# A change to a kernel

A Trainium2 kernel in raw Bass. Each change is traced through the code before it is run; then its result is given, and at the end why.

## The inputs

From the reference program:

~~~python
kernel_name = 'mk_flamingo_gated_d1_seqx_r8_f135c0'
~~~

The reference program's inputs, by name, type and shape:

~~~text
x: float32 [4, 256, 256]
ctx_1024: float32 [4, 256, 128]
g_xattn: float32 [1]
g_ffn: float32 [1]
L0_xattn_in_proj_w: float32 [256, 128]
L0_xattn_conv_w: float32 [256, 4]
L0_xattn_conv_b: float32 [256]
L0_xattn_x_proj_w: float32 [40, 256]
L0_xattn_dt_proj_w: float32 [256, 8]
L0_xattn_dt_proj_b: float32 [256]
L0_xattn_A_log: float32 [256, 16]
L0_xattn_D: float32 [256]
L0_ffn_w_gate: float32 [256, 1024]
L0_ffn_w_up: float32 [256, 1024]
L0_ffn_w_down: float32 [1024, 256]
~~~

## The kernel

This version passes the check below. Parts that the changes do not touch are left out, as marked.

~~~python
from contextlib import ExitStack
import concourse.bass as bass
from concourse import mybir
B, L, D_CTX, D_IN, NS, DR, TAPS, HID = 4, 256, 128, 256, 16, 8, 4, 1024
P = 128
C = D_IN // P
ES = P // NS
GROUPS = D_IN // ES
UNITS = GROUPS // 2
QUADS = 4
SETS = GROUPS // C // QUADS
KB = D_IN // P
IC = HID // (4 * P)
EPS = 1e-5
N_DECAY = 6
N_STATE = 4
N_PROD = 6
SPREAD_AHEAD = 4
T, A, V, G = "tensor", "scalar", "vector", "gpsimd"
ALL = (T, A, V, G)
def order():
    steps = [(ALL, s) for s in (
        [("load",), ("masks",), ("taps",), ("project",), ("context", 0)] + [("conv", 0, q) for q in range(4)]
        + [("gate_in", 0), ("bc", 0), ("tables",), ("step_low", 0), ("step", 0), ("softplus", 0), ("delta", 0),
           ("halves", 0, 0), ("halves", 0, 1), ("context", 1), ("ahead",)])]
    at = {n: [] for n in range(B * UNITS)}
    late = []
    def put(n, engines, *step):
        (at[n] if n < B * UNITS else late).append((engines, step))
    for b in range(B):
        first = UNITS * b
        n = first - UNITS
        if b >= 1:
            if b >= 2:
                put(n - 2, ALL, "context", b)
# ... lines 36 to 43 left out
            put(n + 8, (G, V), "softplus", b)
            put(n + 9, (V, G), "delta", b)
            put(n + 10, (A, V), "halves", b, 0)
            put(n + 11, (A, V), "halves", b, 1)
        if b == 0:
            for i in range(4):
                put(i, (A, G), "split_up", i)
        n = first + UNITS
        put(first + 11, (V,), "finish", b, 0)
        if b < B - 1:
            put(n + 3, (V,), "finish", b, 1)
            put(n + 4, (T,), "residual", b)
            put(n + 5, (V, G), "residual", b)
            put(n + 6, (V,), "norm", b)
            put(n + 7, (T, A), "normed", b)
            put(n + 8, (V,), "normed", b)
            put(n + 8, (T,), "gate", b, 0)
            put(n + 9, (T,), "gate", b, 1)
            put(n + 10, (A,), "gate", b, 0)
            put(n + 10, (A,), "gate", b, 1)
            put(n + 10, (T, A), "gate", b, 2)
            put(n + 10, (T, A), "gate", b, 3)
            for i in range(4):
                put(n + 11 + i, (T,), "up", b, i)
                put(n + 12 + i, (V,), "up", b, i)
            for c in range(IC):
                k = n + 13 + 3 * c
                put(k, (A,), "compare", b, c)
                put(k + 1, (V,), "compare", b, c)
                put(k + 2, (T,), "wins", b, c, 0)
                put(k + 2 + (c == 0), (T,), "wins", b, c, 1)
                put(k + 3, (V,), "wins", b, c, 0)
                put(k + 3 + (c == 0), (V,), "wins", b, c, 1)
            for i in range(3):
                put(n + 20 + i, (T,), "down", b, i)
            put(n + 23, (V,), "down", b, 2)
            for i in range(3):
                put(n + 25 + 2 * i, (T,), "down", b, 3 + i)
            put(n + 30, (V,), "down", b, 5)
    for n in range(B * UNITS):
        steps.append((ALL, ("unit", n // UNITS, n % UNITS)))
        steps += at[n]
    last = B - 1
    steps += late[:8] + [(ALL, s) for s in [("flush",), ("finish", last, 1), ("residual", last), ("norm", last)]]
    late = late[8:]
    steps += late
    steps += [(ALL, s) for s in (
        [("normed", last)]
        + [("gate", last, i) for i in range(2)] + [("up", last, i) for i in range(2)] + [("compare", last, 0)]
        + [("gate", last, i) for i in range(2, 4)] + [("up", last, i) for i in range(2, 4)]
        + [("wins", last, 0, 0), ("wins", last, 0, 1), ("compare", last, 1)]
        + [("wins", last, 1, 0), ("wins", last, 1, 1)] + [("down", last, k) for k in range(6)])]
    return steps
def banks(steps):
    used, at, turn = [[], [], []], {}, 0
    for engines, s in steps:
        kind = s[0]
        if T not in engines:
            continue
        if kind in ("context", "bc", "step_low", "step") or (kind == "conv" and s[2] == 0):
            keys, bank = [s[:2] if kind == "conv" else s], 2
        elif kind == "project":
            keys, bank = [("project", i) for i in range(3)], 2
        elif kind in ("residual", "normed"):
            keys, bank = [s], 0
        elif kind in ("gate", "up", "wins"):
            keys, bank = [s], None
        elif kind == "taps":
            keys, bank = [("taps", i) for i in range(2)], None
        elif kind == "down" and s[2] % 3 == 0:
            keys, bank = [("down", s[1], s[2] // 3)], 1 + s[2] // 3
        else:
            continue
        for key in keys:
            n = bank
            if n is None:
                n, turn = turn, 1 - turn
            at[key] = (n, len(used[n]), used[n][-1] if used[n] else None)
            used[n].append(key)
    return at
def group(k, half):
    within = k % (UNITS // C)
    quad = 2 * (within % 2) + half
    return quad * SETS + within // 2, quad
def gated_block(nc, x, ctx_in, g_mix, g_ffn, in_w, conv_w, conv_b, xproj_w, step_w, step_b, a_log, skip,
                w_gate, w_up, w_down, out):
    F32, BF16, F32R = mybir.dt.float32, mybir.dt.bfloat16, mybir.dt.float32r
    ALU, ACT = mybir.AluOpType, mybir.ActivationFunctionType
    STEPS = order()
    BANK = banks(STEPS)
    with ExitStack() as stack:
        def sb(name, shape, dt=F32):
            return stack.enter_context(nc.sbuf_tensor(name, shape, dt))
        def sem(name):
            return stack.enter_context(nc.semaphore(name))
        x_sb = sb("x_sb", [P, B, C, L])
# ... lines 140 to 143 left out
        step_b_sb = sb("step_b_sb", [P, C])
        skip_sb = sb("skip_sb", [P, C])
        xproj_sb = sb("xproj_sb", [DR + 2 * NS, D_IN])
        step_w_sb = sb("step_w_sb", [P, C, DR])
        a_log_sb = sb("a_log_sb", [GROUPS, P])
        gains_sb = sb("gains_sb", [P, 2])
# ... lines 150 to 166 left out
        gains = sb("gains", [P, 2])
# ... lines 168 to 173 left out
        rstd = sb("rstd", [P, B, C])
        shift = sb("shift", [P, B, C])
        z_gate = sb("z_gate", [P, 2, C, L])
        u = sb("u", [P, 2, C, L])
        bc = sb("bc", [P, 2, 2, L])
        low = sb("low", [DR, 2, L])
        sp_abs = sb("sp_abs", [P, C, L])
        sp_exp = sb("sp_exp", [P, C, L])
        sp_pos = sb("sp_pos", [P, C, L])
        sp_ln = sb("sp_ln", [P, C, L])
        sp_back = sb("sp_back", [P, C, L])
        sp_lost = sb("sp_lost", [P, C, L])
        delta = sb("delta", [P, C, L])
        du = sb("du", [P, C, L])
# ... lines 188 to 207 left out
        dec_ps = [stack.enter_context(nc.psum_tensor(f"dec_ps{i}", [P, 2, L], F32)) for i in range(2)]
        drv_ps = [stack.enter_context(nc.psum_tensor(f"drv_ps{i}", [P, 2, L], F32)) for i in range(2)]
        y_ps = stack.enter_context(nc.psum_tensor("y_ps", [P, C, L], F32))
        work = [stack.enter_context(nc.psum_tensor(f"work{i}", [P, 2, L], F32)) for i in range(3)]
        ctx_loaded = [sem(f"ctx_loaded{b}") for b in range(B)]
        x_loaded = [sem(f"x_loaded{b}") for b in range(B)]
        taps_loaded, small_loaded = sem("taps_loaded"), sem("small_loaded")
        up_loaded, down_loaded = sem("up_loaded"), sem("down_loaded")
        stored = [sem(f"stored{i}") for i in range(4)]
        blank, masks_ready, pads_ready = sem("blank"), sem("masks_ready"), sem("pads_ready")
        masks_cast, diags_ready, taps_ready = sem("masks_cast"), sem("diags_ready"), sem("taps_ready")
        project_ready, a_raw, a_ready, gains_ready = sem("project_ready"), sem("a_raw"), sem("a_ready"), sem("gains_ready")
        hi_ready, lo_ready = sem("hi_ready"), sem("lo_ready")
        filled = [sem(f"filled{i}") for i in range(3)]
        ctx_turned = sem("ctx_turned")
        x_stats, x_moments, x_veps, x_rstd, x_shift = (sem(n) for n in ("x_stats", "x_moments", "x_veps", "x_rstd", "x_shift"))
        u_ready, z_ready, bc_ready, low_ready = (sem(n) for n in ("u_ready", "z_ready", "bc_ready", "low_ready"))
        abs_ready, pos_ready, exp_ready, ln_ready = (sem(n) for n in ("abs_ready", "pos_ready", "exp_ready", "ln_ready"))
        back_ready, lost_ready, sum_ready, delta_ready, du_ready = (
            sem(n) for n in ("back_ready", "lost_ready", "sum_ready", "delta_ready", "du_ready"))
        delta_hi, delta_lo, du_hi, du_lo = (sem(n) for n in ("delta_hi", "delta_lo", "du_hi", "du_lo"))
# ... lines 229 to 238 left out
        def steps_of(engine):
            return [step for engines, step in STEPS if engine in engines]
        def has(eng, key):
            n, before, _ = BANK[key]
            eng.wait_ge(filled[n], before + 1)
            return work[n]
        def last_read(key):
            kind, b = key[0], key[1]
            if kind == "wins":
                return kept_ready, 8 * b + 4 * key[2] + 2 * key[3] + 2
            return {
                "taps": lambda: (taps_ready, b + 1), "project": lambda: (project_ready, b + 1),
                "context": lambda: (ctx_turned, b + 1), "conv": lambda: (u_ready, b + 1),
                "bc": lambda: (bc_ready, b + 1), "step_low": lambda: (low_ready, b + 1),
                "step": lambda: (pos_ready, b + 1), "residual": lambda: (x2_ready, C * (b + 1)),
                "normed": lambda: (xnt_lo_ready, b + 1), "gate": lambda: (gate_ready, 4 * b + key[2] + 1),
                "up": lambda: (h_ready, 4 * b + key[2] + 1), "down": lambda: (result_ready, 2 * b + key[2] + 1),
            }[kind]()
        def index(b, k):
            return UNITS * b + k
        @block.sync
        def _(sp):
            sp.dma_start(in_w_sb[:], in_w.rearrange("(c p) d -> p c d", p=P)).then_inc(taps_loaded, 16)
            sp.dma_start(conv_w_sb[:], conv_w.rearrange("(c p) k -> p c k", p=P)).then_inc(taps_loaded, 16)
            sp.dma_start(ctx_sb[:, 0], ctx_in[0].rearrange("(c p) d -> p c d", p=P)).then_inc(ctx_loaded[0], 16)
            sp.dma_start(x_sb[:, 0], x[0].rearrange("(c p) d -> p c d", p=P)).then_inc(x_loaded[0], 16)
            for dst, src in ((conv_b_sb, conv_b), (step_b_sb, step_b), (skip_sb, skip)):
                sp.dma_start(dst[:], src.rearrange("(c p) -> p c", p=P), allow_slow_non_contiguous=True).then_inc(small_loaded, 16)
            sp.dma_start(xproj_sb[:], xproj_w).then_inc(small_loaded, 16)
            sp.dma_start(step_w_sb[:], step_w.rearrange("(c p) r -> p c r", p=P)).then_inc(small_loaded, 16)
            sp.dma_start(a_log_sb[:], a_log.rearrange("(g e) n -> g (e n)", e=ES)).then_inc(small_loaded, 16)
            sp.dma_start(gains_sb[:, 0:1], g_mix[None, :].broadcast_to([P, 1])).then_inc(small_loaded, 16)
            sp.dma_start(gains_sb[:, 1:2], g_ffn[None, :].broadcast_to([P, 1])).then_inc(small_loaded, 16)
            for b in range(1, B):
                sp.dma_start(ctx_sb[:, b], ctx_in[b].rearrange("(c p) d -> p c d", p=P)).then_inc(ctx_loaded[b], 16)
                sp.dma_start(x_sb[:, b], x[b].rearrange("(c p) d -> p c d", p=P)).then_inc(x_loaded[b], 16)
            sp.dma_start(up_raw[:, :, 0], w_gate.rearrange("(k p) i -> p k i", p=P)).then_inc(up_loaded, 16)
            sp.dma_start(up_raw[:, :, 1], w_up.rearrange("(k p) i -> p k i", p=P)).then_inc(up_loaded, 16)
            sp.dma_start(down_sb[:], w_down.rearrange("(c p j) n -> p c j n", p=P, j=4)).then_inc(down_loaded, 16)
            for b in range(B):
                for tt in range(2):
                    sp.wait_ge(result_ready, 2 * b + tt + 1)
                    sp.dma_start(out[b, tt * P:(tt + 1) * P], result[:, b % 2, tt]).then_inc(stored[2 * (b % 2) + tt], 16)
            for i in range(4):
                sp.wait_ge(stored[i], 16 * B // 2)
        @block.gpsimd
        def _(pool):
            for step in steps_of(G):
# ... lines 287 to 308 left out
                elif kind == "context":
                    pool.wait_ge(pads_ready, 2)
                    pool.wait_ge(x_veps, b + 1)
                    pool.tensor_tensor(rstd[:, b], veps[:, b], power[:], ALU.pow).then_inc(x_rstd, 1)
                elif kind == "split_up":
                    k, w = divmod(step[1], 2)
                    pool.wait_ge(hi_ready, step[1] + 1)
                    pool.tensor_tensor(up_lo[:, k, w], up_raw[:, k, w].rearrange("p (g j) -> p j g", j=4),
                                       up_hi[:, k, w].bitcast(F32), ALU.subtract).then_inc(lo_ready, 1)
                elif kind == "softplus":
                    pool.wait_ge(pos_ready, b + 1)
                    pool.wait_ge(ln_ready, b + 1)
                    if b:
                        pool.wait_ge(delta_ready, b)
                    pool.tensor_tensor(sp_abs[:], sp_pos[:], sp_ln[:], ALU.add).then_inc(sum_ready, 1)
                elif kind == "delta":
                    pool.wait_ge(delta_ready, b + 1)
                    if b:
                        pool.wait_ge(du_lo, 2 * b)
                    pool.tensor_tensor(du[:], delta[:], u[:, b % 2], ALU.mult).then_inc(du_ready, 1)
                elif kind == "unit":
                    n = index(*step[1:])
                    pool.wait_ge(scanned, n + 1)
                    pool.wait_ge(bc_ready, b + 1)
                    if n >= N_PROD:
                        pool.wait_ge(summed, (n - N_PROD) // 2 + 1)
                    pool.tensor_tensor(prod[:, n % N_PROD], state[:, n % N_STATE],
                                       bc[:, b % 2, 1:2].broadcast_to([P, 2, L]), ALU.mult).then_inc(prod_ready, 1)
                elif kind == "residual":
                    pool.wait_ge(s_veps, b + 1)
                    pool.tensor_tensor(rstd2[:, b], veps2[:, b], power[:], ALU.pow).then_inc(s_rstd, 1)
        @block.scalar
        def _(act):
# ... lines 342 to 353 left out
                last.then_inc(decay_ready, 1)
            for step in steps_of(A):
                kind, b = step[0], step[1] if len(step) > 1 else None
                if kind == "load":
                    act.preload_act_table_set("silu_and_others")
                elif kind == "masks":
                    act.wait_ge(small_loaded, 16 * 8)
                    act.activation(gains[:], gains_sb[:], ACT.Tanh).then_inc(gains_ready, 1)
                    act.wait_ge(masks_ready, 5)
                    act.activation(spread_r[:], spread_f[:], ACT.Copy).then_inc(masks_cast, 1)
                    act.activation(plus_b[:], ident[:], ACT.Copy).then_inc(masks_cast, 1)
                    act.activation(minus_b[:], ident[:], ACT.Copy, scale=-1.0).then_inc(masks_cast, 1)
                elif kind == "taps":
                    for i in range(2):
                        bank = has(act, ("taps", i))
                        act.activation(in_taps[:, 2 * i:2 * i + 2, :], bank[:], ACT.Copy).then_inc(taps_ready, 1)
                elif kind == "project":
                    act.wait_ge(project_ready, 2)
                    bank = has(act, ("project", 2))
                    act.activation(a_exp[:], bank[:, 0, 0:GROUPS], ACT.Copy).then_inc(project_ready, 1)
                elif kind == "context":
                    bank = has(act, step)
                    if b:
                        act.wait_ge(pads_ready, 1)
                    if b >= 2:
                        has(act, ("conv", b - 2))
                    act.activation(ctx_t[:, b % 2, TAPS - 1:], bank[:].rearrange("p a t -> p (a t)")[:, 0:L],
                                   ACT.Copy).then_inc(ctx_turned, 1)
                elif kind == "gate_in":
                    act.preload_act_table_set("silu_and_others")
                    bank = has(act, ("conv", b))
                    if b >= 2:
                        act.wait_ge(mixed_ready, C * (b - 1))
                    for c in range(C):
                        last = act.activation(u[:, b % 2, c], bank[:, c], ACT.Silu, bias=conv_b_sb[:, c:c + 1])
                    last.then_inc(u_ready, 1)
                    act.wait_ge(x_shift, b + 1)
                    for c in range(C):
                        last = act.activation(z_gate[:, b % 2, c], x_sb[:, b, c], ACT.Silu, bias=shift[:, b, c:c + 1],
                                              scale=rstd[:, b, c:c + 1])
                    last.then_inc(z_ready, 1)
                    act.preload_act_table_set("natural_log_exp_and_others")
                elif kind == "bc":
                    bank = has(act, step)
                    if b >= 2:
                        act.wait_ge(prod_ready, UNITS * (b - 1))
                    act.activation(bc[:, b % 2], bank[:], ACT.Copy).then_inc(bc_ready, 1)
                elif kind == "step_low":
                    bank = has(act, step)
                    act.activation(low[:, b % 2], bank[0:DR, 0], ACT.Copy).then_inc(low_ready, 1)
                elif kind == "softplus":
                    bank = has(act, ("step", b))
                    if b:
                        act.wait_ge(exp_ready, b)
                        act.wait_ge(sum_ready, b)
                        act.wait_ge(delta_ready, b)
                    for c in range(C):
                        last = act.activation(sp_abs[:, c], bank[:, c], ACT.Abs, bias=step_b_sb[:, c:c + 1])
                    last.then_inc(abs_ready, 1)
                    for c in range(C):
                        last = act.activation(sp_pos[:, c], bank[:, c], ACT.Relu, bias=step_b_sb[:, c:c + 1])
                    last.then_inc(pos_ready, 1)
                    act.wait_ge(abs_ready, b + 1)
                    act.activation(sp_exp[:], sp_abs[:], ACT.Exp, scale=-1.0).then_inc(exp_ready, 1)
                    act.wait_ge(exp_ready, b + 1)
                    act.activation(sp_ln[:], sp_exp[:], ACT.Ln, bias=1.0).then_inc(ln_ready, 1)
                elif kind == "halves":
                    if b >= 2:
                        act.wait_ge(du_spread, UNITS * (b - 1))
                        act.wait_ge(delta_spread, UNITS * (b - 1))
                    src, dst, ready, done = ((delta, delta_h, delta_ready, delta_hi), (du, du_h, du_ready, du_hi))[step[2]]
                    act.wait_ge(ready, b + 1)
                    for q in range(2):
                        rows = slice(64 * q, 64 * q + 64)
                        act.activation(dst[rows, b % 2, q], src[rows], ACT.Copy).then_inc(done, 1)
                elif kind == "tables":
                    act.wait_ge(project_ready, 3)
                    act.activation(a_neg[:], a_exp[:], ACT.Exp).then_inc(a_raw, 1)
                    act.wait_ge(a_raw, 1)
                    act.activation(a_exp[:], a_neg[:], ACT.Copy, scale=-1.0).then_inc(a_raw, 1)
                    act.wait_ge(a_raw, 2)
                    act.activation(a_neg[:], a_exp[:], ACT.Copy).then_inc(a_ready, 1)
# ... lines 436 to 453 left out
                elif kind == "gate":
# ... lines 455 to 460 left out
                    act.activation(gate_s[:, i // 2, 2 * (i % 2):2 * (i % 2) + 2], bank[:],
                                   ACT.Silu).then_inc(gate_ready, 1)
                    if i == 3 and b < B - 1:
                        act.preload_act_table_set("natural_log_exp_and_others")
# ... lines 465 to 471 left out
        def _(dve):
            for step in steps_of(V):
                kind, b = step[0], step[1] if len(step) > 1 else None
                if kind == "taps":
                    dve.wait_ge(taps_loaded, 32)
                    dve.wait_ge(masks_ready, 1)
                    for c in range(C):
# ... lines 479 to 481 left out
                elif kind == "project":
                    bank = has(dve, ("project", 0))
                    W = DR + 2 * NS
# ... lines 485 to 488 left out
                    dve.tensor_copy(c_wide[:].rearrange("p c (e n) -> p c e n", n=NS),
                                    src[:, :, None, DR + NS:W].broadcast_to([P, C, ES, NS])).then_inc(project_ready, 1)
                    bank = has(dve, ("project", 1))
                    dve.tensor_copy(step_wt[:], bank[0:DR].rearrange("p a t -> p (a t)")[:, 0:D_IN]).then_inc(project_ready, 1)
                elif kind == "context":
                    dve.wait_ge(x_loaded[b], 16)
                    for c in range(C):
                        dve.bn_stats(stats[:, b, c], x_sb[:, b, c]).then_inc(x_stats, 1)
                    for c in range(C):
                        dve.wait_ge(x_stats, C * b + c + 1)
                        dve.bn_aggr(moments[:, b, c], stats[:, b, c]).then_inc(x_moments, 1)
                    dve.wait_ge(x_moments, C * (b + 1))
                    dve.tensor_scalar(veps[:, b], moments[:, b, :, 1], EPS, None, ALU.add).then_inc(x_veps, 1)
                    dve.wait_ge(x_rstd, b + 1)
                    dve.scalar_tensor_tensor(shift[:, b], moments[:, b, :, 0], -1.0, rstd[:, b], ALU.mult,
                                             ALU.mult).then_inc(x_shift, 1)
                elif kind == "softplus":
                    dve.wait_ge(exp_ready, b + 1)
                    dve.tensor_scalar(sp_back[:], sp_exp[:], 1.0, 1.0, ALU.add, ALU.subtract).then_inc(back_ready, 1)
                    dve.wait_ge(back_ready, b + 1)
                    dve.tensor_tensor(sp_lost[:], sp_exp[:], sp_back[:], ALU.subtract).then_inc(lost_ready, 1)
                elif kind == "delta":
                    dve.wait_ge(lost_ready, b + 1)
                    dve.wait_ge(sum_ready, b + 1)
                    if b:
                        dve.wait_ge(delta_lo, 2 * b)
                        dve.wait_ge(delta_hi, 2 * b)
                        dve.wait_ge(du_ready, b)
                    dve.tensor_tensor(delta[:], sp_abs[:], sp_lost[:], ALU.add).then_inc(delta_ready, 1)
                elif kind == "halves":
                    src, dst, hi, done = ((delta, delta_h, delta_hi, delta_lo), (du, du_h, du_hi, du_lo))[step[2]]
                    for q in range(2):
                        dve.wait_ge(hi, 2 * b + q + 1)
                        rows, other = slice(64 * q, 64 * q + 64), slice(64 - 64 * q, 128 - 64 * q)
                        dve.tensor_tensor(dst[other, b % 2, q], src[rows], dst[rows, b % 2, q].bitcast(F32),
                                          ALU.subtract).then_inc(done, 1)
                elif kind == "unit":
# ... lines 526 to 529 left out
                    dve.tensor_tensor(drive[:], drive[:], bc[:, b % 2, 0:1].broadcast_to([P, 2, L]),
                                      ALU.mult).then_inc(drive_ready, 1)
                    dve.wait_ge(drive_ready, n + 1)
                    dve.wait_ge(decay_ready, n + 1)
                    if n >= N_STATE:
                        dve.wait_ge(prod_ready, n - N_STATE + 1)
                    dve.tensor_tensor_scan(state[:, n % N_STATE].rearrange("p a t -> p (a t)"),
                                           decay[:, n % N_DECAY].rearrange("p a t -> p (a t)"),
                                           drive[:].rearrange("p a t -> p (a t)"), 0.0, ALU.mult,
                                           ALU.add).then_inc(scanned, 1)
                elif kind == "finish":
                    c = step[2]
                    n = C * b + c
                    dve.wait_ge(summed, UNITS // 2 // C * (n + 1))
                    dve.wait_ge(z_ready, b + 1)
                    dve.wait_ge(u_ready, b + 1)
                    if b:
                        has(dve, ("residual", b - 1))
                    dve.scalar_tensor_tensor(mixed[:, c], u[:, b % 2, c], skip_sb[:, c:c + 1], y_ps[:, c], ALU.mult,
                                             ALU.add).then_inc(skip_added, 1)
                    dve.wait_ge(skip_added, n + 1)
                    dve.tensor_tensor(mixed[:, c], mixed[:, c], z_gate[:, b % 2, c], ALU.mult).then_inc(mixed_ready, 1)
                elif kind == "residual":
                    bank = has(dve, step)
                    dve.wait_ge(gains_ready, 1)
                    dve.wait_ge(x_loaded[b], 16)
                    for c in range(C):
                        last = dve.scalar_tensor_tensor(x2[:, b, c], bank[:, c], gains[:, 0:1], x_sb[:, b, c],
# ... lines 558 to 565 left out
                    dve.wait_ge(s_moments, C * (b + 1))
                    dve.tensor_scalar(veps2[:, b], moments2[:, b, :, 1], EPS, None, ALU.add).then_inc(s_veps, 1)
                elif kind == "norm":
                    dve.wait_ge(s_rstd, b + 1)
                    if b:
                        has(dve, ("normed", b - 1))
                    for c in range(C):
                        dve.tensor_scalar(xn[:, c], x2[:, b, c], moments2[:, b, c, 0:1], rstd2[:, b, c:c + 1],
                                          ALU.subtract, ALU.mult).then_inc(xn_ready, 1)
                elif kind == "normed":
                    bank = has(dve, step)
                    dve.wait_ge(xnt_hi_ready, b + 1)
                    dve.tensor_tensor(xnt_lo[:], bank[:], xnt_hi[:].bitcast(F32), ALU.subtract).then_inc(xnt_lo_ready, 1)
                elif kind == "up":
# ... lines 580 to 585 left out
                    mem = slice(2 * (i % 2), 2 * (i % 2) + 2)
                    dve.tensor_tensor(h[:, i // 2, mem], gate_s[:, i // 2, mem], bank[:], ALU.mult).then_inc(h_ready, 1)
                elif kind == "compare":
                    c = step[2]
# ... lines 590 to 607 left out
                elif kind == "down" and step[2] % 3 == 2:
# ... lines 609 to 613 left out
                    dve.scalar_tensor_tensor(result[:, b % 2, tt], bank[:, 0], gains[:, 1:2],
                                             x2[:, b, tt], ALU.mult, ALU.add).then_inc(result_ready, 1)
        @block.tensor
        def _(pe):
            def take(key):
                n, _, prior = BANK[key]
                if prior:
                    pe.wait_ge(*last_read(prior))
                return work[n]
            def spread(n, src, dst, ready):
                b, k = divmod(n, UNITS)
                c = k // (UNITS // C)
                for half in range(2):
                    g, quad = group(k, half)
                    last = pe.matmul(dst[n % 2][:, half], spread_r[:, g % ES], src[:, b % 2, quad // 2, c],
                                     start=True, stop=True)
                last.then_inc(ready, 1)
            def spread_delta(n):
                if n % UNITS == 0:
                    pe.wait_ge(delta_hi, 2 * (n // UNITS + 1))
                    pe.wait_ge(delta_lo, 2 * (n // UNITS + 1))
                if n >= 2:
                    pe.wait_ge(decay_ready, n - 1)
                spread(n, delta_h, dec_ps, delta_spread)
            def spread_du(n):
                if n % UNITS == 0:
                    pe.wait_ge(du_hi, 2 * (n // UNITS + 1))
                    pe.wait_ge(du_lo, 2 * (n // UNITS + 1))
                if n >= 2:
                    pe.wait_ge(scanned, n - 1)
                spread(n, du_h, drv_ps, du_spread)
            def sum_states(s):
                b, r = divmod(s, UNITS // 2)
                c, r = divmod(r, SETS)
                pe.wait_ge(prod_ready, 2 * s + 2)
                if r == 0 and s >= SETS:
                    pe.wait_ge(skip_added, C * b + c)
                for quad in range(QUADS):
                    n = 2 * s + quad // 2
                    last = pe.matmul(y_ps[32 * quad:32 * quad + 32, c], gather[:, r], prod[:, n % N_PROD, quad % 2],
                                     start=(r == 0), stop=(r == SETS - 1), tile_position=(0, 32 * quad))
                last.then_inc(summed, 1)
            for step in steps_of(T):
                kind, b = step[0], step[1] if len(step) > 1 else None
                if kind == "taps":
                    for i in range(2):
                        bank = take(("taps", i))
                        for k in range(2):
                            for c in range(C):
                                pe.wait_ge(diags_ready, c + 1)
                                last = pe.matmul(bank[:, k, c * P:(c + 1) * P], in_w_sb[:, c], taps_d[:, c, 2 * i + k],
                                                 start=True, stop=True)
                        last.then_inc(filled[BANK["taps", i][0]], 1)
                elif kind == "project":
                    pe.wait_ge(small_loaded, 16 * 8)
                    bank = take(("project", 0))
                    W = DR + 2 * NS
                    for c in range(C):
                        last = pe.transpose(bank[:, c, 0:W], xproj_sb[:, c * P:(c + 1) * P], ident[0:W, 0:W])
                    last.then_inc(filled[2], 1)
                    bank = take(("project", 1))
                    for c in range(C):
                        last = pe.transpose(bank[0:DR, 0, c * P:(c + 1) * P], step_w_sb[:, c], ident[:])
                    last.then_inc(filled[2], 1)
                    bank = take(("project", 2))
                    pe.transpose(bank[:, 0, 0:GROUPS], a_log_sb[:], ident[0:GROUPS, 0:GROUPS]).then_inc(filled[2], 1)
                elif kind == "context":
                    pe.wait_ge(ctx_loaded[b], 16)
                    bank = take(step)
                    for c in range(C):
                        last = pe.transpose(bank[:, 0, c * P:(c + 1) * P], ctx_sb[:, b, c], ident[:])
                    last.then_inc(filled[2], 1)
                elif kind == "conv":
                    q = step[2]
# ... lines 688 to 698 left out
                    if q == 3:
                        last.then_inc(filled[BANK["conv", b][0]], 1)
                elif kind == "bc":
                    pe.wait_ge(u_ready, b + 1)
                    bank = take(step)
                    if b == 0:
                        pe.wait_ge(project_ready, 2)
                    for i, w in enumerate((b_wide, c_wide)):
                        for c in range(C):
                            last = pe.matmul(bank[:, i], w[:, c], u[:, b % 2, c], start=(c == 0), stop=(c == C - 1))
                    last.then_inc(filled[2], 1)
                elif kind == "step_low":
                    bank = take(step)
                    for c in range(C):
                        last = pe.matmul(bank[0:DR, 0], xproj_t[:, c, 0:DR], u[:, b % 2, c], start=(c == 0), stop=(c == C - 1))
                    last.then_inc(filled[2], 1)
                elif kind == "step":
                    pe.wait_ge(low_ready, b + 1)
                    bank = take(step)
                    for c in range(C):
                        last = pe.matmul(bank[:, c], step_wt[:, c * P:(c + 1) * P], low[:, b % 2], start=True, stop=True)
                    last.then_inc(filled[2], 1)
                elif kind == "ahead":
                    pe.wait_ge(masks_cast, 3)
# ... lines 723 to 736 left out
                elif kind == "residual":
                    pe.wait_ge(mixed_ready, C * (b + 1))
                    bank = take(step)
                    for lt in range(C):
                        for c in range(C):
                            last = pe.transpose(bank[:, lt, c * P:(c + 1) * P], mixed[:, c, lt * P:(lt + 1) * P], ident[:])
                    last.then_inc(filled[BANK[step][0]], 1)
                elif kind == "normed":
                    pe.wait_ge(xn_ready, C * (b + 1))
                    bank = take(step)
                    for k in range(KB):
                        for lt in range(C):
                            last = pe.transpose(bank[:, k, lt * P:(lt + 1) * P], xn[:, lt, k * P:(k + 1) * P], ident[:])
                    last.then_inc(filled[BANK[step][0]], 1)
                elif kind in ("gate", "up"):
                    i, w = step[2], 0 if kind == "gate" else 1
# ... lines 753 to 759 left out
                    for m in range(2):
# ... lines 761 to 763 left out
                        for t, (a, x_, k) in enumerate(terms):
                            last = pe.matmul(bank[:, m], a[:, k, w, j, cols], x_[:, k], start=(t == 0),
                                             stop=(t == len(terms) - 1))
                    last.then_inc(filled[BANK[step][0]], 1)
                elif kind == "wins":
                    _, _, c, pair = step
# ... lines 770 to 773 left out
                    for m in range(2):
                        for t, (sign, at) in enumerate(terms[2 * pair + m]):
                            last = pe.matmul(bank[:, m], sign[:], beats[:, c, at], start=(t == 0), stop=(t == 2))
                    last.then_inc(filled[BANK[step][0]], 1)
                elif kind == "down":
                    q = step[2]
# ... lines 780 to 792 left out
                    if third == 2:
                        last.then_inc(filled[BANK[key][0]], 1)
_INS = ['x', 'ctx_1024', 'g_xattn', 'g_ffn', 'L0_xattn_in_proj_w', 'L0_xattn_conv_w', 'L0_xattn_conv_b',
        'L0_xattn_x_proj_w', 'L0_xattn_dt_proj_w', 'L0_xattn_dt_proj_b', 'L0_xattn_A_log', 'L0_xattn_D',
        'L0_ffn_w_gate', 'L0_ffn_w_up', 'L0_ffn_w_down']
def kernel(**inputs):
# ... lines 799 to 803 left out
    for name in _INS:
        a = _np.ascontiguousarray(inputs[name])
        arrays[f"in_{name}_dram"] = a
        args.append(nc.dram_tensor(f"in_{name}_dram", a.shape, mybir.dt.from_np(a.dtype), kind="ExternalInput").ap())
    args.append(nc.dram_tensor("out_dram", (B, L, D_IN), mybir.dt.float32, kind="ExternalOutput").ap())
# ... lines 809 to 812 left out
~~~

## The check

Each version is built for the chip and then run in the instruction-level simulator with its race detector on. The run must end, and the outputs must be finite and agree with the reference within bounds. A version can fail by a data race, a semaphore race, a deadlock, NaN or inf, wrong values, a read of memory that it has not written, or a refusal by the build. The simulator fills memory that was never written with NaN and refuses most reads of bytes that still belong to an earlier tile. The race detector takes semaphore waits and drains, with what follows from them, as order. Queue order serves between TensorE's matmuls and transposes, except in the row-tile case below; on another engine it does not order a compute instruction's write after an earlier compute instruction's read, whatever the distance. It also counts as data races, when nothing orders them, two engines on one PSUM bank and 32-partition quadrant, reads included; two matmuls from different row tiles of one tiling mode into one bank and quadrant; and two Pool instructions in which different Q7 cores both read or both write the same 16 partitions, the cores being counted from each operand's start partition. A wait on an engine's compute instruction covers its earlier compute instructions. Most reads of SBUF or PSUM bytes last written under another tensor's name are refused, padding included.

## Change 1, to the kernel above

~~~diff
--- before.py
+++ after.py
@@ -18,15 +18,16 @@
 SPREAD_AHEAD = 4
 T, A, V, G = "tensor", "scalar", "vector", "gpsimd"
 ALL = (T, A, V, G)
+FRONT = ("context", "conv", "gate_in", "bc", "step_low", "step", "softplus", "delta", "halves")
 def order():
     steps = [(ALL, s) for s in (
         [("load",), ("masks",), ("taps",), ("project",), ("context", 0)] + [("conv", 0, q) for q in range(4)]
-        + [("gate_in", 0), ("bc", 0), ("tables",), ("step_low", 0), ("step", 0), ("softplus", 0), ("delta", 0),
+        + [("gate_in", 0), ("step_low", 0), ("step", 0), ("bc", 0), ("tables",), ("softplus", 0), ("delta", 0),
            ("halves", 0, 0), ("halves", 0, 1), ("context", 1), ("ahead",)])]
-    at = {n: [] for n in range(B * UNITS)}
-    late = []
+    front = {n: [] for n in range(B * UNITS)}
+    behind = {n: [] for n in range(B * UNITS)}
     def put(n, engines, *step):
-        (at[n] if n < B * UNITS else late).append((engines, step))
+        (front if step[0] in FRONT else behind)[n].append((engines, step))
     for b in range(B):
         first = UNITS * b
         n = first - UNITS
@@ -47,52 +48,59 @@
             put(n + 11, (A, V), "halves", b, 1)
         if b == 0:
             for i in range(4):
-                put(i, (A, G), "split_up", i)
+                put(6 + 2 * i, (A, G), "split_up", i)
         n = first + UNITS
         put(first + 11, (V,), "finish", b, 0)
-        if b < B - 1:
-            put(n + 3, (V,), "finish", b, 1)
-            put(n + 4, (T,), "residual", b)
-            put(n + 5, (V, G), "residual", b)
-            put(n + 6, (V,), "norm", b)
-            put(n + 7, (T, A), "normed", b)
-            put(n + 8, (V,), "normed", b)
-            put(n + 8, (T,), "gate", b, 0)
-            put(n + 9, (T,), "gate", b, 1)
-            put(n + 10, (A,), "gate", b, 0)
-            put(n + 10, (A,), "gate", b, 1)
-            put(n + 10, (T, A), "gate", b, 2)
-            put(n + 10, (T, A), "gate", b, 3)
-            for i in range(4):
-                put(n + 11 + i, (T,), "up", b, i)
-                put(n + 12 + i, (V,), "up", b, i)
-            for c in range(IC):
-                k = n + 13 + 3 * c
-                put(k, (A,), "compare", b, c)
-                put(k + 1, (V,), "compare", b, c)
-                put(k + 2, (T,), "wins", b, c, 0)
-                put(k + 2 + (c == 0), (T,), "wins", b, c, 1)
-                put(k + 3, (V,), "wins", b, c, 0)
-                put(k + 3 + (c == 0), (V,), "wins", b, c, 1)
+        if b == B - 1:
+            continue
+        quick = b == B - 2
+        put(n + 3, (V,), "finish", b, 1)
+        put(n + 4, (T,), "residual", b)
+        put(n + 4 if quick else n + 5, (V, G), "residual", b)
+        put(n + 5 if quick else n + 6, (V,), "norm", b)
+        put(n + 5 if quick else n + 7, (T, A), "normed", b)
+        put(n + 6 if quick else n + 8, (V,), "normed", b)
+        gates = (6, 6, 7, 7, 7) if quick else (8, 9, 10, 11, 11)
+        for i in range(4):
+            put(n + gates[i], (T,), "gate", b, i)
+        for i in range(4):
+            put(n + gates[4], (A,), "gate", b, i)
+        ups = n + (8 if quick else 12)
+        for i in range(4):
+            put(ups + (i // 2 if quick else i), (T,), "up", b, i)
+            put(ups + 1 + (i // 2 if quick else i), (V,), "up", b, i)
+        for c in range(IC):
+            k = ups + ((1 + c) if quick else (2 + 2 * c))
+            put(k, (A,), "compare", b, c)
+            put(k + 1, (V,), "compare", b, c)
+            put(k + 2, (T,), "wins", b, c, 0)
+            put(k + 2, (T,), "wins", b, c, 1)
+            put(k + 3, (V,), "wins", b, c, 0)
+            put(k + 3, (V,), "wins", b, c, 1)
+        if quick:
             for i in range(3):
-                put(n + 20 + i, (T,), "down", b, i)
-            put(n + 23, (V,), "down", b, 2)
-            for i in range(3):
-                put(n + 25 + 2 * i, (T,), "down", b, 3 + i)
-            put(n + 30, (V,), "down", b, 5)
+                put(n + 13 + i, (T,), "down", b, i)
+            continue
+        for i in range(3):
+            put(n + 21 + i, (T,), "down", b, i)
+        put(n + 24, (V,), "down", b, 2)
+        for i in range(3):
+            put(n + 25 + i, (T,), "down", b, 3 + i)
+        put(n + 28, (V,), "down", b, 5)
     for n in range(B * UNITS):
         steps.append((ALL, ("unit", n // UNITS, n % UNITS)))
-        steps += at[n]
+        steps += front[n] + behind[n]
     last = B - 1
-    steps += late[:8] + [(ALL, s) for s in [("flush",), ("finish", last, 1), ("residual", last), ("norm", last)]]
-    late = late[8:]
-    steps += late
+    steps += [((T,), ("flush",)), ((V,), ("finish", last, 1)), ((V,), ("down", last - 1, 2)),
+              ((T, V, G), ("residual", last))]
+    steps += [((T,), ("down", last - 1, k)) for k in range(3, 6)]
     steps += [(ALL, s) for s in (
-        [("normed", last)]
+        [("norm", last), ("normed", last)]
         + [("gate", last, i) for i in range(2)] + [("up", last, i) for i in range(2)] + [("compare", last, 0)]
         + [("gate", last, i) for i in range(2, 4)] + [("up", last, i) for i in range(2, 4)]
         + [("wins", last, 0, 0), ("wins", last, 0, 1), ("compare", last, 1)]
-        + [("wins", last, 1, 0), ("wins", last, 1, 1)] + [("down", last, k) for k in range(6)])]
+        + [("wins", last, 1, 0), ("wins", last, 1, 1)])]
+    steps += [((V,), ("down", last - 1, 5))] + [(ALL, ("down", last, k)) for k in range(6)]
     return steps
 def banks(steps):
     used, at, turn = [[], [], []], {}, 0
@@ -100,7 +108,9 @@
         kind = s[0]
         if T not in engines:
             continue
-        if kind in ("context", "bc", "step_low", "step") or (kind == "conv" and s[2] == 0):
+        if kind in ("bc", "step_low") and s[1] == 0:
+            keys, bank = [s], 0 if kind == "bc" else 1
+        elif kind in ("context", "bc", "step_low", "step") or (kind == "conv" and s[2] == 0):
             keys, bank = [s[:2] if kind == "conv" else s], 2
         elif kind == "project":
             keys, bank = [("project", i) for i in range(3)], 2
@@ -211,7 +221,7 @@
         work = [stack.enter_context(nc.psum_tensor(f"work{i}", [P, 2, L], F32)) for i in range(3)]
         ctx_loaded = [sem(f"ctx_loaded{b}") for b in range(B)]
         x_loaded = [sem(f"x_loaded{b}") for b in range(B)]
-        taps_loaded, small_loaded = sem("taps_loaded"), sem("small_loaded")
+        taps_loaded, proj_loaded, small_loaded = sem("taps_loaded"), sem("proj_loaded"), sem("small_loaded")
         up_loaded, down_loaded = sem("up_loaded"), sem("down_loaded")
         stored = [sem(f"stored{i}") for i in range(4)]
         blank, masks_ready, pads_ready = sem("blank"), sem("masks_ready"), sem("pads_ready")
@@ -261,14 +271,14 @@
             sp.dma_start(in_w_sb[:], in_w.rearrange("(c p) d -> p c d", p=P)).then_inc(taps_loaded, 16)
             sp.dma_start(conv_w_sb[:], conv_w.rearrange("(c p) k -> p c k", p=P)).then_inc(taps_loaded, 16)
             sp.dma_start(ctx_sb[:, 0], ctx_in[0].rearrange("(c p) d -> p c d", p=P)).then_inc(ctx_loaded[0], 16)
-            sp.dma_start(x_sb[:, 0], x[0].rearrange("(c p) d -> p c d", p=P)).then_inc(x_loaded[0], 16)
+            sp.dma_start(xproj_sb[:], xproj_w).then_inc(proj_loaded, 16)
+            sp.dma_start(step_w_sb[:], step_w.rearrange("(c p) r -> p c r", p=P)).then_inc(proj_loaded, 16)
+            sp.dma_start(a_log_sb[:], a_log.rearrange("(g e) n -> g (e n)", e=ES)).then_inc(proj_loaded, 16)
             for dst, src in ((conv_b_sb, conv_b), (step_b_sb, step_b), (skip_sb, skip)):
                 sp.dma_start(dst[:], src.rearrange("(c p) -> p c", p=P), allow_slow_non_contiguous=True).then_inc(small_loaded, 16)
-            sp.dma_start(xproj_sb[:], xproj_w).then_inc(small_loaded, 16)
-            sp.dma_start(step_w_sb[:], step_w.rearrange("(c p) r -> p c r", p=P)).then_inc(small_loaded, 16)
-            sp.dma_start(a_log_sb[:], a_log.rearrange("(g e) n -> g (e n)", e=ES)).then_inc(small_loaded, 16)
             sp.dma_start(gains_sb[:, 0:1], g_mix[None, :].broadcast_to([P, 1])).then_inc(small_loaded, 16)
             sp.dma_start(gains_sb[:, 1:2], g_ffn[None, :].broadcast_to([P, 1])).then_inc(small_loaded, 16)
+            sp.dma_start(x_sb[:, 0], x[0].rearrange("(c p) d -> p c d", p=P)).then_inc(x_loaded[0], 16)
             for b in range(1, B):
                 sp.dma_start(ctx_sb[:, b], ctx_in[b].rearrange("(c p) d -> p c d", p=P)).then_inc(ctx_loaded[b], 16)
                 sp.dma_start(x_sb[:, b], x[b].rearrange("(c p) d -> p c d", p=P)).then_inc(x_loaded[b], 16)
@@ -317,13 +327,12 @@
                                        up_hi[:, k, w].bitcast(F32), ALU.subtract).then_inc(lo_ready, 1)
                 elif kind == "softplus":
                     pool.wait_ge(pos_ready, b + 1)
-                    pool.wait_ge(ln_ready, b + 1)
-                    if b:
-                        pool.wait_ge(delta_ready, b)
-                    pool.tensor_tensor(sp_abs[:], sp_pos[:], sp_ln[:], ALU.add).then_inc(sum_ready, 1)
-                elif kind == "delta":
+                    pool.wait_ge(lost_ready, b + 1)
+                    pool.tensor_tensor(sp_abs[:], sp_pos[:], sp_lost[:], ALU.add).then_inc(sum_ready, 1)
+                elif kind == "delta" and b:
                     pool.wait_ge(delta_ready, b + 1)
                     if b:
+                        pool.wait_ge(du_hi, 2 * b)
                         pool.wait_ge(du_lo, 2 * b)
                     pool.tensor_tensor(du[:], delta[:], u[:, b % 2], ALU.mult).then_inc(du_ready, 1)
                 elif kind == "unit":
@@ -357,8 +366,6 @@
                 if kind == "load":
                     act.preload_act_table_set("silu_and_others")
                 elif kind == "masks":
-                    act.wait_ge(small_loaded, 16 * 8)
-                    act.activation(gains[:], gains_sb[:], ACT.Tanh).then_inc(gains_ready, 1)
                     act.wait_ge(masks_ready, 5)
                     act.activation(spread_r[:], spread_f[:], ACT.Copy).then_inc(masks_cast, 1)
                     act.activation(plus_b[:], ident[:], ACT.Copy).then_inc(masks_cast, 1)
@@ -381,17 +388,21 @@
                                    ACT.Copy).then_inc(ctx_turned, 1)
                 elif kind == "gate_in":
                     act.preload_act_table_set("silu_and_others")
+                    if b == 0:
+                        act.wait_ge(small_loaded, 16 * 5)
+                        act.activation(gains[:], gains_sb[:], ACT.Tanh).then_inc(gains_ready, 1)
                     bank = has(act, ("conv", b))
                     if b >= 2:
                         act.wait_ge(mixed_ready, C * (b - 1))
                     for c in range(C):
                         last = act.activation(u[:, b % 2, c], bank[:, c], ACT.Silu, bias=conv_b_sb[:, c:c + 1])
                     last.then_inc(u_ready, 1)
-                    act.wait_ge(x_shift, b + 1)
-                    for c in range(C):
-                        last = act.activation(z_gate[:, b % 2, c], x_sb[:, b, c], ACT.Silu, bias=shift[:, b, c:c + 1],
-                                              scale=rstd[:, b, c:c + 1])
-                    last.then_inc(z_ready, 1)
+                    for z in {0: (), 1: (0, 1)}.get(b, (b,)):
+                        act.wait_ge(x_shift, z + 1)
+                        for c in range(C):
+                            last = act.activation(z_gate[:, z % 2, c], x_sb[:, z, c], ACT.Silu,
+                                                  bias=shift[:, z, c:c + 1], scale=rstd[:, z, c:c + 1])
+                        last.then_inc(z_ready, 1)
                     act.preload_act_table_set("natural_log_exp_and_others")
                 elif kind == "bc":
                     bank = has(act, step)
@@ -410,13 +421,13 @@
                     for c in range(C):
                         last = act.activation(sp_abs[:, c], bank[:, c], ACT.Abs, bias=step_b_sb[:, c:c + 1])
                     last.then_inc(abs_ready, 1)
-                    for c in range(C):
-                        last = act.activation(sp_pos[:, c], bank[:, c], ACT.Relu, bias=step_b_sb[:, c:c + 1])
-                    last.then_inc(pos_ready, 1)
                     act.wait_ge(abs_ready, b + 1)
                     act.activation(sp_exp[:], sp_abs[:], ACT.Exp, scale=-1.0).then_inc(exp_ready, 1)
                     act.wait_ge(exp_ready, b + 1)
                     act.activation(sp_ln[:], sp_exp[:], ACT.Ln, bias=1.0).then_inc(ln_ready, 1)
+                    for c in range(C):
+                        last = act.activation(sp_pos[:, c], bank[:, c], ACT.Relu, bias=step_b_sb[:, c:c + 1])
+                    last.then_inc(pos_ready, 1)
                 elif kind == "halves":
                     if b >= 2:
                         act.wait_ge(du_spread, UNITS * (b - 1))
@@ -508,13 +519,16 @@
                     dve.wait_ge(back_ready, b + 1)
                     dve.tensor_tensor(sp_lost[:], sp_exp[:], sp_back[:], ALU.subtract).then_inc(lost_ready, 1)
                 elif kind == "delta":
-                    dve.wait_ge(lost_ready, b + 1)
+                    dve.wait_ge(ln_ready, b + 1)
                     dve.wait_ge(sum_ready, b + 1)
                     if b:
                         dve.wait_ge(delta_lo, 2 * b)
                         dve.wait_ge(delta_hi, 2 * b)
                         dve.wait_ge(du_ready, b)
-                    dve.tensor_tensor(delta[:], sp_abs[:], sp_lost[:], ALU.add).then_inc(delta_ready, 1)
+                    dve.tensor_tensor(delta[:], sp_abs[:], sp_ln[:], ALU.add).then_inc(delta_ready, 1)
+                    if b == 0:
+                        dve.wait_ge(delta_ready, 1)
+                        dve.tensor_tensor(du[:], delta[:], u[:, 0], ALU.mult).then_inc(du_ready, 1)
                 elif kind == "halves":
                     src, dst, hi, done = ((delta, delta_h, delta_hi, delta_lo), (du, du_h, du_hi, du_lo))[step[2]]
                     for q in range(2):
@@ -665,7 +679,7 @@
                                                  start=True, stop=True)
                         last.then_inc(filled[BANK["taps", i][0]], 1)
                 elif kind == "project":
-                    pe.wait_ge(small_loaded, 16 * 8)
+                    pe.wait_ge(proj_loaded, 16 * 3)
                     bank = take(("project", 0))
                     W = DR + 2 * NS
                     for c in range(C):
@@ -706,12 +720,12 @@
                     for i, w in enumerate((b_wide, c_wide)):
                         for c in range(C):
                             last = pe.matmul(bank[:, i], w[:, c], u[:, b % 2, c], start=(c == 0), stop=(c == C - 1))
-                    last.then_inc(filled[2], 1)
+                    last.then_inc(filled[BANK[step][0]], 1)
                 elif kind == "step_low":
                     bank = take(step)
                     for c in range(C):
                         last = pe.matmul(bank[0:DR, 0], xproj_t[:, c, 0:DR], u[:, b % 2, c], start=(c == 0), stop=(c == C - 1))
-                    last.then_inc(filled[2], 1)
+                    last.then_inc(filled[BANK[step][0]], 1)
                 elif kind == "step":
                     pe.wait_ge(low_ready, b + 1)
                     bank = take(step)
~~~

### Trace

1. The hunks in order.
 - `order()`: `step_low 0` and `step 0` now precede `bc 0` and `tables`. The placement lists are split into front and behind, `split_up` moves, and the b=2 block becomes "quick" with a new tail.
 - `banks()`: `bc 0` goes to work0 and `step_low 0` to work1.
 - Semaphores and DMAs: `proj_loaded` is new, `small_loaded` now counts 5 DMAs, and the x[0] load moves later.
 - Pool: softplus sums `sp_pos` and `sp_lost`. `du` for b=0 leaves Pool, and a `du_hi` wait is added.
 - ACT: the gains Tanh moves to gate_in 0, `z_gate` 0 is made in gate_in 1, and Relu follows Ln.
 - DVE: delta adds `sp_ln`, and DVE makes `du` for b=0.
 - PE: project waits on `proj_loaded`, and bc and step_low increment `filled[BANK[step][0]]`.

2. Constants: ES=8, GROUPS=32, UNITS=16, C=2, SETS=4. `put` now indexes a dict of 0..63. For b=2, n=48 and the highest printed key is 48+15=63. For b=1, n=32 and the highest is 32+28=60. `split_up` lands at 6, 8, 10 and 12. The printed part raises no KeyError; part of `order` is left out.

3. PE start order: taps, project, context 0, conv 0 q0..q3, gate_in 0 (no PE branch is printed for it), step_low 0, step 0, bc 0. The old order had bc before step_low, and bc opens with `pe.wait_ge(u_ready, b + 1)`. The step_low branch has only `bank = take(step)` before it reads `u[:, b % 2, c]`. Does `take` now supply the missing wait?

4. `banks` by hand. taps 0 gets `turn`=0, so work0; taps 1 gets work1. project 0, 1, 2, context 0 and conv 0 all go to work2. step_low 0 goes to work1, so its prior is ("taps", 1). step 0 goes to work2 with prior ("conv", 0). bc 0 goes to work0 with prior ("taps", 0).
 `last_read(("taps", 1))` is `(taps_ready, 2)`. ACT makes those increments after copying `in_taps`, long before `u` exists. So `take` at step_low 0 says nothing about `u_ready`.

5. `xproj_t` is also read by step_low 0, and the old bc covered it with `project_ready` 2. Here `take(("context", 0))` has prior ("project", 2), which gives `project_ready` ≥ 3. ACT makes the third increment only after `act.wait_ge(project_ready, 2)`. DVE's second increment covers its earlier instructions, so that operand is ordered.

6. Could an earlier PE wait cover `u`? ACT writes `u[:, 0, c]` in gate_in after `bank = has(act, ("conv", b))`. That needs the `filled[2]` increment carried by conv q=3's last matmul. A PE wait for `u_ready` 1 before that matmul would be a deadlock, so the omitted conv lines cannot supply it in a running kernel. Between that matmul and step_low 0, no PE wait is printed that can be met only after `u`. The first waits that would serve, `low_ready` and `take(step 0)` giving `u_ready` 1, both stand after the step_low matmuls.
 PE and ACT are independent processors ordered only by semaphores, as the Trainium skill's overview states. PE goes directly from conv to step_low, while ACT still has to see the bank and run a Silu over [128, 256] twice. Hence the PE read and the ACT write of `u[:, 0]` are unordered, and the read comes first in practice. For b≥1 the bc step still precedes step_low if the front placement keeps its order; those lines are left out.

7. Softplus: does Pool overwrite `sp_abs` while ACT's Exp reads it? Pool waits `lost_ready`, which follows DVE's `exp_ready` wait, so the read is done. `sp_ln` is rewritten only after ACT's `delta_ready` b. `sp_lost` is rewritten after DVE waited `sum_ready` in the previous delta. The step bank's last reader is now Relu, and `pos_ready` marks exactly that. The sum is the same three terms in another order.

8. `du`: DVE writes it for b=0 after `delta_ready` 1. Pool writes b=1 after `delta_ready` 2, `du_hi` 2 and `du_lo` 2. DVE's delta 1 waits `du_ready` 1, so the two engines' increments are ordered. DVE tensor_tensor on SBUF operands is legal.

9. `z_gate`: gate_in 0 makes none; gate_in 1 makes z=0 and then z=1, so `z_ready` reaches 1 and 2. finish (0, 0) at unit 11 waits 1. Slot 0 is rewritten at b=2 after `mixed_ready` 2. Gains: 3 + 2 DMAs give 80, matching `16 * 5`. Project: three DMAs give 48, matching `16 * 3`. DVE's `skip_sb` read follows `z_ready`, itself after ACT's small_loaded wait.

10. Banks: bc 0 increments `filled[0]` and ACT's `has` waits on that index. The next tenant of work0 waits `bc_ready` 1 if its prior is bc 0. The same holds for work1 with `low_ready`. bc 0 on work0 takes `taps_ready` 1, so the old reader is finished.

11. Weighing: steps 3 to 6 give one certain fault at start-up. step_low 0 reads `u[:, 0]` with no order against the ACT Silu that writes it. Because this is the buffer's first use, the same read may also show as unwritten memory or NaN, which makes G and E the neighbouring labels. The root is an unordered read and write on two engines, and the race detector is on. The forecast is a data race on `u`, at PE's step_low 0 against ACT's gate_in 0.

Verdict before the run: it fails with a data race (chance of passing: 4 in 100).

### Result

The version failed with a data race.

~~~text
RaceCondition: Single-core race (core 0)
WRITE(u) without proper synchronization with prior op READ(u) which is PE instruction #24, but this WRITE is only synchronized with PE instructions through #23.
Prior Instruction I-1889 :  PE Matmult wait:S[taps_ready]>=2 out=[dt.float32@work1_set:[[512, 8], [1, 256]]] in=[dt.float32@u_set:[[1024, 128], [1, 256]], dt.float32@xproj_t_set:[[80, 128], [1, 8]]] start_tensor_calc=True stop_tensor_calc=False tile_size=(128, 32) tile_position=(0, 0) 
Current Instruction I-438 : ACT Activation wait:S[filled2]>=5 out=[dt.float32@u_set:[[1024, 128], [1, 256]]] in=[dt.float32@work2_set:[[512, 128], [1, 256]], dt.float32@conv_b_sb_set:[[2, 128], [1, 1]], 1, 0] func=ActivationFunctionType.Silu 
~~~

## Trying a fix

Step 6 found it. PE Matmult #24 (I-1889), a read of `u_set` and `xproj_t_set`, waits only on `taps_ready` 2; the ACT Silu (I-438), on `filled2` 5, is ordered after PE #23. The `step_low` branch has to supply its own wait for `u_ready`, as `bc` does.

~~~diff
--- before.py
+++ after.py
@@ -723,4 +723,5 @@
                     last.then_inc(filled[BANK[step][0]], 1)
                 elif kind == "step_low":
+                    pe.wait_ge(u_ready, b + 1)
                     bank = take(step)
                     for c in range(C):
~~~

The wait puts the first reader of `u[:, 0]` after both Silu writes, and the new order of `step_low` and `bc` stays. ACT's gate_in 0 needs only loads and the conv fill, all issued before, so no cycle is closed there; for later b the wait should repeat that of `bc`. What remains is a second fault that the early stop hid, in the moved placements or the tail, where some lines are left out. Chance of passing: 80 in 100.

The patched version deadlocked.

~~~text
DeadlockException: Deadlock detected!
simulate(): machine quiescent with 40 timeline(s) still parked — deadlock:
  core 0 I-1640: parked on SemWait { wait: SyncWait { sync_type: semaphore, id: 157, ant_name: Some("du_spread"), wait_mode: sem_ge_imm, wait_value: Some(57), wait_reg: None }, receive_overhead_ns: 11 }
  core 0 I-2843: parked on DeviceAcquire { device: Engine { engine: PE, component: WAIT_STAGE }, role: OTHER, parts: DeviceParts { mask: 65535, mode: 0 } }
  core 0 I-2843: parked on SemWait { wait: SyncWait { sync_type: semaphore, id: 178, ant_name: Some("result_ready"), wait_mode: sem_ge_imm, wait_value: Some(3), wait_reg: None }, receive_overhead_ns: 29 }
  core 0 I-2844: parked on DeviceAcquire { device: Engine { engine: PE, component: WAIT_STAGE }, role: OTHER, parts: DeviceParts { mask: 65535, mode: 0 } }
[cut]
~~~

### A second try, on top of the first

The race is gone; a deadlock it hid shows, from the new placement. PE is parked on `result_ready` 3, the last read of ("down", 1, 0) in work1. That key is taken in slot 53, and its third ends with `down 1, 2` in slot 55. But the quick gates stand in slot 54, and an even number of earlier turns puts gate (2, 1) on work1. PE thus waits for a count that needs its own later `down`. DVE, likely the party at `du_spread` 57 (unit 56), stands before its `down` in slot 56. The lines `n + 21 + i` and `n + 24` set it off. The third must end before that gate, and DVE must read it by slot 55, which it evidently reached. The former offsets 20 and 23 give both; the quick gates stay. The list is cut.

~~~diff
--- before.py
+++ after.py
@@ -83,6 +83,6 @@
             continue
         for i in range(3):
-            put(n + 21 + i, (T,), "down", b, i)
-        put(n + 24, (V,), "down", b, 2)
+            put(n + 20 + i, (T,), "down", b, i)
+        put(n + 23, (V,), "down", b, 2)
         for i in range(3):
             put(n + 25 + i, (T,), "down", b, 3 + i)
~~~

For b=1 PE issues `down` in slots 52 to 54, with the last ahead of the batch 2 gates in slot 54, and DVE reads the bank in slot 55, which needs no later PE work. The DVE `wins` of batch 1 end in slot 51, so the first `down` should find its operands. Batch 0 moves likewise, to 36 to 38 and 39. The remaining risk is a wait in the left-out lines or a fault in the tail. Chance of passing: 80 in 100.

The patched version passed the check.

The run confirms both patches together; the patched version was not run on a chip. The patch cures the race and the deadlock. It gives up the change's one-slot delay of the first `down` third, and of its DVE read, for batches 0 and 1, though the deadlock needed it only for batch 1. The second try's "even number of earlier turns" holds for gate (2, 0): 26 turns stand before it, which puts it on work0 and gate (2, 1), the next turn, on work1. The message names no step, and the lines in which a gate takes its bank are left out; that PE was parked at gate (2, 1) rests on the printed schedule and bank order. That DVE had reached unit 56 was inferred from `du_spread` 57, and its left-out waits were guessed. The tail shares the passing run, with no test of its own.

## Why change 1 failed

Two rules decide. The first is that a read and a write on two engines need semaphore order, whichever comes first in practice. Before the change, bc's `pe.wait_ge(u_ready, b + 1)` guarded `u`, and so did the bank waits on work2 for bc 0 and step_low 0. The move to work1 and the new step order removed all of that ahead of step_low 0. The rule comes from the check, and the Trainium skill's architecture overview agrees that engines run independently and only semaphores order them.

The second is that a wait must not stand, in its engine's own order, ahead of an instruction on which its count depends. It follows from the code, in which TensorE takes its steps in sequence. Before the change batch 1's first `down` third ended in slot 54 and the batch 2 gates began in slot 56, so the bank was free in time.

A chip would be harmed by both. TensorE can run on from conv while ACT still has the Silu to do, so `low`, and the step size built from it, could come from stale bytes. The crossed waits would hang it. Neither was run on a chip.

The trace in hindsight. The forecast was right about the first result. Step 6 decided it, on step 4's bank walk; both hold, and the message settles step 6's claim that no earlier wait covers `u`. Step 11 speaks only of a fault at start-up, which is true, but its weighing left out a second fault, in the schedule. Step 2 checked the new keys only for range, and step 10 walked only the start-up banks, so the deadlock between batch 1's `down` and batch 2's gates went unseen until the race was gone. Recounted: keys up to 63 and 60, `small_loaded` 80, `proj_loaded` 48 and `project_ready` 3 all hold. Step 11 left open whether unwritten memory or NaN would show first; the result settles that as a race. Steps 2 and 6 lean on left-out lines of `order` for the placements of b ≥ 1, and step 9's `z_ready` wait also depends on where those lines put gate_in 1.

To carry over. When steps are reordered on one engine, list every semaphore wait that the step formerly in front performed, and check that each operand of the step moved ahead is still ordered by some wait that comes before its use, directly or through what follows from it. A bank-reuse wait whose prior tenant has changed may no longer cover it. Where slots move, walk each shared bank through the whole schedule too: the wait for a tenant's last read must not depend, directly or through another engine, on anything that the waiting engine issues later.
